# A change to a kernel

A Trainium2 kernel in raw Bass. Each change is traced through the code before it is run; then its result is given, and at the end why.

## The inputs

From the reference program:

~~~python
kernel_name = 'mk_vit_tower_d1_tok_img768_r4_c83518'
~~~

The reference program's inputs, by name, type and shape:

~~~text
x: float32 [64, 3, 224, 224]
L0_tok_W: float32 [192, 768]
L0_tok_b: float32 [192]
L0_attn_wq: float32 [192, 192]
L0_attn_bq: float32 [192]
L0_attn_wk: float32 [192, 192]
L0_attn_bk: float32 [192]
L0_attn_wv: float32 [192, 192]
L0_attn_bv: float32 [192]
L0_attn_wo: float32 [192, 192]
L0_attn_bo: float32 [192]
L0_ffn_Wg: float32 [192, 4]
L0_ffn_bg: float32 [4]
L0_ffn_W1: float32 [4, 192, 768]
L0_ffn_b1: float32 [4, 768]
L0_ffn_W2: float32 [4, 768, 192]
L0_ffn_b2: float32 [4, 192]
~~~

## The kernel

This version passes the check below. Parts that the changes do not touch are left out, as marked.

~~~python
from contextlib import ExitStack
import concourse.bass as bass
import numpy as np
from concourse import mybir
from concourse.alu_op_type import AluOpType as ALU
F32 = mybir.dt.float32
BF16 = mybir.dt.bfloat16
I32 = mybir.dt.int32
U32 = mybir.dt.uint32
ACT = mybir.ActivationFunctionType
AX = mybir.AxisListType
B, CH, IMG, PATCH = 64, 3, 224, 16
E, NH, HD = 192, 12, 16
NE, HID = 4, 768
SIDE = IMG // PATCH
TOK = SIDE * SIDE
NTOK = B * TOK
# ... lines 18 to 20 left out
GT = GI * TOK
# ... lines 22 to 24 left out
KC = E // 2
PJ = PD // 128
HG = KC // HD
HALF = GT // 2
CAP = 98 * 128
FT = 128
NFT = 102
LIST = NE * CAP + 4 * FT
FILLS = 12
ROW = E + 2
# ... lines 35 to 37 left out
NSPLIT = len(Q_PARTS)
SK = NSPLIT * HD
assert NTOK <= CAP and NTOK // FT + NE - 1 <= NFT and LIST % (128 * FILLS) == 0 and SK + 2 <= 128
# ... lines 41 to 80 left out
def body_jobs(kind):
    if kind == "prologue":
# ... lines 83 to 95 left out
KINDS = ["prologue", "first", "mid", "last", "tail"]
# ... lines 97 to 108 left out
def uses_before(kind, g, b):
    c = {k: TABLES[k][1][b] for k in KINDS}
    if kind == "prologue":
        return 0
    if kind == "first":
        return c["prologue"]
    if kind == "mid":
        return (g - 1) * c["mid"] + (c["prologue"] + c["first"])
    n = c["prologue"] + c["first"] + (NG - 2) * c["mid"]
    return n if kind == "last" else n + c["last"]
def wait(eng, sem, value):
    if not (isinstance(value, int) and value <= 0):
        eng.wait_ge(sem, value)
class Body:
    def __init__(self, kind, g, parity, earlier=None, earlier_prev=None):
        self.kind, self.g, self.parity = kind, g, parity
        self.earlier = g // 2 if earlier is None else earlier
        self.earlier_prev = (g - 1) // 2 if earlier is None else earlier_prev
        self.next = g + 1 if kind != "prologue" else 0
        self.next_par = 1 - parity if kind != "prologue" else 0
        self.steps = {"prologue": 0, "tail": 0}.get(kind, GI)
    def bank(self, i, job, arg):
        table = TABLES[self.kind][0]
        b, n = table[(i, job, arg)] if (i, job, arg) in table else table[(i - 1, job, arg)]
        return b, uses_before(self.kind, self.g, b) + n
    def jobs(self, i, slot):
        return [(j, a) for s, j, a in body_jobs(self.kind)[i] if s == slot]
    def finished(self, i, tile_of):
        prev = (tile_of == "wo" and i == 0) or (tile_of == "D" and i <= 1) or tile_of == "route"
        if self.kind == "tail":
            return NG - 1, (NG - 1) % 2, (NG - 1) // 2
        return (self.g - 1, 1 - self.parity, self.earlier_prev) if prev else (self.g, self.parity, self.earlier)
def all_bodies(eng, run):
    run(Body("prologue", 0, 0))
    run(Body("first", 0, 0))
    with eng.Fori(0, (NG - 2) // 2) as pair:
        run(Body("mid", pair * 2 + 1, 1, pair, pair))
        run(Body("mid", pair * 2 + 2, 0, pair + 1, pair))
    run(Body("last", NG - 1, 1))
    run(Body("tail", NG, 0))
def build(nc, xT, wtok, wqk, wv, wo, w1, b1, w2, btok, bqk, bv, bo, wg, bg, b2, rope_cos, rope_sin,
          ident_in, tri_in, ones_in, scan_mask, desc_in, base_in, tokid_in, tvec_in, out):
    rows_d = nc.dram_tensor("token_rows", (NTOK + 1, ROW), F32, kind="Internal").ap()
    parts_d = [nc.dram_tensor(f"parts{f}", (3, 2 * E, HALF), BF16, kind="Internal").ap() for f in range(2)]
    list_d = nc.dram_tensor("expert_lists", (LIST, 1), I32, kind="Internal").ap()
    with ExitStack() as whole:
        def sem(name):
            return whole.enter_context(nc.semaphore(name))
        def sb_in(ctx, name, shape, dt=F32):
            return ctx.enter_context(nc.sbuf_tensor(name, shape, dt))
        def sb(name, shape, dt=F32):
            return sb_in(whole, name, shape, dt)
        w1_sb = sb("w1_sb", [KC + 1, NE, 2, HID])
        w2_sb = sb("w2_sb", [128, NE, PJ, E])
        ident = sb("ident", [128, 128])
        identb = sb("identb", [128, 128], BF16)
        places = sb("places", [TP, NE])
        base_sb = sb("base_sb", [TP, NE])
        tvec = sb("tvec", [1, NFT])
        tile_expert = sb("tile_expert", [1, NFT], I32)
        tile_place = sb("tile_place", [1, NFT], I32)
        wtok_loaded = sem("wtok_loaded")
        loaded = sem("loaded")
        loaded2 = sem("loaded2")
        rows_stored = [sem(f"rows_stored{p}") for p in range(2)]
# ... lines 174 to 179 stand in the diff
        with ExitStack() as ctx:
            def s1(name, shape, dt=F32):
                return sb_in(ctx, name, shape, dt)
            wtok_sb = s1("wtok_sb", [128, PJ, E])
            wqk_sb = s1("wqk_sb", [KC + 1, 2, 2 * E])
            wv_sb = s1("wv_sb", [KC + 1, 2, E])
            wo_sb = s1("wo_sb", [KC + 1, 2, E])
            btok_sb = s1("btok_sb", [TP, E])
            wg_sb = s1("wg_sb", [TP, NE, E])
            bg_sb = s1("bg_sb", [TP, NE])
            cos_sb = s1("cos_sb", [TP, NT, 2, 4])
            sin_sb = s1("sin_sb", [TP, NT, 2, 4])
            tri = s1("tri", [TP, TP])
            ones = s1("ones", [TP, TP])
            mask_sb = s1("mask_sb", [TP, NE * NT])
            desc_sb = s1("desc_sb", [TP, NE])
            tok_now = s1("tok_now", [TP, 2, NT], I32)
            half_neg = s1("half_neg", [TP, 2])
            sentinels = s1("sentinels", [128, LIST // 128 // FILLS], I32)
            nowhere = s1("nowhere", [TP, 1], I32)
            zero_row = s1("zero_row", [1, ROW])
            x_sb = s1("x_sb", [128, NT, PJ, TP])
            h = s1("h", [TP, 2, NT, E])
            stats = s1("stats", [TP, 2, 6])
            mv = s1("mv", [TP, 2, 2])
            rstd = s1("rstd", [TP, 2, 1])
            hn = s1("hn", [TP, 2, E])
            hnT = s1("hnT", [KC + 1, 2, GT])
            qk = s1("qk", [TP, 2, 2 * E])
            rot = s1("rot", [TP, 2 * NH, 2, 4])
            qkT = s1("qkT", [KC, 4, TP])
            parts = [s1(f"part{n}", [KC, 4, GT], BF16) for n in range(3)]
            qst = s1("qst", [SK + 2, NH, GT], BF16)
            kst = s1("kst", [SK + 2, NH, GT], BF16)
            v_sb = s1("v_sb", [QC, 2, 2 * GI, NH, HD + 1])
            nmax = s1("nmax", [QC, 2, NH])
            nrest = s1("nrest", [QC, 2, NH])
            nparts = s1("nparts", [QC, 2, 2 * NH], BF16)
            nT = s1("nT", [2 * NH, TOK], BF16)
            prob = s1("prob", [QC, 4, 2, TOK])
            oT = s1("oT", [128, 3, TOK])
            rden = s1("rden", [QC, 2, NH])
            on = s1("on", [QC, 2, E])
            onT = s1("onT", [KC + 1, 2, GT])
            h2 = s1("h2", [TP, 2, NT, ROW])
            stats2 = s1("stats2", [TP, 2, 6])
            hn2 = s1("hn2", [TP, E])
            junk = s1("junk", [TP, NE, E])
            logit = s1("logit", [TP, NE, NT])
            top = s1("top", [TP, NT])
            pick = s1("pick", [TP, NE, NT])
            hot = s1("hot", [TP, NE, NT])
            seen = s1("seen", [TP, NE, NT])
            start = s1("start", [TP, NE])
            place = s1("place", [TP, NE, NT])
            place1 = s1("place1", [TP, NT])
            place_i = s1("place_i", [TP, 2, NT], I32)
            s_bank = [ctx.enter_context(nc.psum_tensor(f"s_bank{n}", [128, 512], F32)) for n in range(2)]
            st_bank = [ctx.enter_context(nc.psum_tensor(f"st_bank{n}", [128, 512], F32)) for n in range(2)]
            o_bank = ctx.enter_context(nc.psum_tensor("o_bank", [128, 512], F32))
            work = [ctx.enter_context(nc.psum_tensor(f"work{n}", [128, 512], F32)) for n in range(WORK_BANKS)]
            work_written = [sem(f"work_written{n}") for n in range(WORK_BANKS)]
            work_read = [sem(f"work_read{n}") for n in range(WORK_BANKS)]
            x_in = [sem(f"x_in{t}") for t in range(NT)]
            stats_made = sem("stats_made")
            mv_made = sem("mv_made")
            eps_added = sem("eps_added")
            rstd_made = sem("rstd_made")
            hn_made = sem("hn_made")
            rope_step = sem("rope_step")
            roped = sem("roped")
            split_step = sem("split_step")
            split_made = sem("split_made")
            parts_out = [sem(f"parts_out{f}") for f in range(2)]
            stacked = [sem(f"stacked{f}") for f in range(2)]
            s_written = sem("s_written")
            max_made = sem("max_made")
            nmax_step = sem("nmax_step")
            nparts_made = sem("nparts_made")
            shifted = sem("shifted")
            st_written = sem("st_written")
            exp_made = sem("exp_made")
            pv_written = sem("pv_written")
            o_read = sem("o_read")
            rden_made = sem("rden_made")
            h2_made = sem("h2_made")
            stats2_made = sem("stats2_made")
            mv2_made = sem("mv2_made")
            eps2_added = sem("eps2_added")
            rstd2_made = sem("rstd2_made")
            hn2_made = sem("hn2_made")
            logit_made = sem("logit_made")
            route_step = sem("route_step")
            seen_made = sem("seen_made")
            placed = sem("placed")
            o_cleared = sem("o_cleared")
            STACK_INC = 16 * 2 * NSPLIT
            HOT_STEPS, ROUTE_STEPS = 6, 11
            block = ctx.enter_context(nc.Block())
            @block.sync
            def _(sp):
                def load_x(group, t):
                    if isinstance(group, int):
                        src = xT[group * NT + t]
                    else:
                        src = xT.rearrange("(g t) p n -> g t p n", t=NT)[bass.ds(group, 1), t, :, :].rearrange(
                            "g p n -> (g p) n")
                    sp.dma_start(x_sb[:, t, :, :].rearrange("p j n -> p (j n)"), src).then_inc(x_in[t], 16)
                for t in range(2):
                    load_x(0, t)
                sp.dma_start(wtok_sb[:], wtok).then_inc(wtok_loaded, 16)
                consts = [(btok_sb, btok), (ident, ident_in), (wqk_sb[0:KC], wqk), (wqk_sb[KC:KC + 1, 1, :], bqk),
                          (cos_sb, rope_cos), (sin_sb, rope_sin), (wv_sb[0:KC], wv), (wv_sb[KC:KC + 1, 1, :], bv),
                          (wo_sb[0:KC], wo), (wo_sb[KC:KC + 1, 1, :], bo), (wg_sb, wg), (bg_sb, bg), (tri, tri_in), (ones, ones_in),
                          (mask_sb, scan_mask), (desc_sb, desc_in), (base_sb, base_in), (places, base_in),
                          (tok_now[:, 1, :], tokid_in), (tvec, tvec_in)]
                for dst, src in consts:
                    d = dst if isinstance(dst, bass.AP) else dst[tuple([slice(None)] * len(dst.shape))]
                    sp.dma_start(d, src).then_inc(loaded, 16)
# ... lines 299 to 313 stand in the diff
                    wait(sp, st_written, (group * GI + 2 * f - 2) * NH)
                    settle(sp)
                    cols = slice(f * HALF, (f + 1) * HALF)
                    wait(sp, stacked[f], group * STACK_INC)
                    for which in range(3):
                        sp.dma_start(parts_d[f][which].rearrange("(c p) t -> p c t", c=4),
                                     parts[which][:, :, cols]).then_inc(parts_out[f], 16)
                    sp.wait_ge(parts_out[f], (group + 1) * 48)
                    for n in range(NSPLIT):
                        for dst, a, which in ((qst, 0, Q_PARTS[n]), (kst, E, K_PARTS[n])):
                            sp.dma_start(dst[n * HD:(n + 1) * HD, :, cols],
                                         parts_d[f][which, a:a + E].rearrange("(h d) t -> d h t", d=HD)
                                         ).then_inc(stacked[f], 16)
                def shift(i, step):
                    b, n = step
                    sp.wait_ge(work_read[b], n + 1)
                    for s in range(2):
                        sp.dma_start(qst[SK + s:SK + s + 1, :, i * TOK:(i + 1) * TOK],
                                     nT[s * NH:(s + 1) * NH, :]
                                     ).then_inc(shifted, 16)
                def run(bd):
                    g = bd.g
                    if bd.kind == "prologue":
                        for t in range(NT):
# ... lines 338 to 343 stand in the diff
                        return
                    for i in range(GI):
                        if i == 0:
                            stack(g, 1)
                        if i == 2 and bd.kind != "last":
                            stack(g + 1, 0)
                        if i == 2 and bd.kind != "first":
                            store_rows(g - 1, 1 - bd.parity)
                        for t in A_TILES[i]:
                            if bd.kind == "last":
                                break
                            if isinstance(g, int) and g + 2 >= NG:
                                break
                            load_next(bd, i, t)
                        if not (bd.kind == "last" and i == 3):
                            shift((i + 1) % GI, bd.bank(i, "trM", 0))
                def load_next(bd, i, t):
                    b, n = bd.bank(i, "patchA", t)
                    sp.wait_ge(work_read[b], n + 1)
                    load_x(bd.next + 1, t)
                def store_rows(group, par):
                    sp.wait_ge(rstd2_made, group * NT + NT)
                    dst = (rows_d[0:NTOK].rearrange("(g t p) c -> g p t c", t=NT, p=TP)[group]
                           if isinstance(group, int) else
                           rows_d[0:NTOK].rearrange("(g t p) c -> g p t c", t=NT, p=TP)[bass.ds(group, 1)]
                           .rearrange("g p t c -> (g p) t c"))
                    sp.dma_start(dst, h2[:, par, :, :]).then_inc(rows_stored[par], 16)
                run(Body("prologue", 0, 0))
                run(Body("first", 0, 0))
                with sp.Fori(0, (NG - 2) // 2 - 1) as pair:
                    run(Body("mid", pair * 2 + 1, 1, pair, pair))
                    run(Body("mid", pair * 2 + 2, 0, pair + 1, pair))
                run(Body("mid", NG - 3, 1))
                run(Body("mid", NG - 2, 0))
                run(Body("last", NG - 1, 1))
                run(Body("tail", NG, 0))
                sp.wait_ge(rows_stored[0], 16 * (NG // 2 + 1))
                sp.wait_ge(rows_stored[1], 16 * (NG // 2 + 1))
                sp.wait_ge(loaded2, 48)
            @block.tensor
            def _(pe):
                def wait_read(bd, i, job, arg):
                    b, n = bd.bank(i, job, arg)
                    pe.wait_ge(work_read[b], n + 1)
                def begin(bd, i, job, arg):
                    b, n = bd.bank(i, job, arg)
                    wait(pe, work_read[b], n)
                    return work[b], work_written[b]
                def patchA(bd, i, t):
                    bank, written = begin(bd, i, "patchA", t)
                    pe.wait_ge(x_in[t], (bd.next + 1) * 16)
                    for j in range(PJ // 2):
                        pe.matmul(bank[0:TP, 0:E], x_sb[:, t, j, :], wtok_sb[:, j, :], start=(j == 0), stop=False)
                def patchB(bd, i, t):
                    b, _ = bd.bank(i, "patchA", t)
                    bank, written = work[b], work_written[b]
                    for j in range(PJ // 2, PJ):
                        mm = pe.matmul(bank[0:TP, 0:E], x_sb[:, t, j, :], wtok_sb[:, j, :],
                                       start=(j == 0), stop=(j == PJ - 1))
                    mm.then_inc(written, 1)
                def trH(bd, i, t):
# ... lines 405 to 411 stand in the diff
                    tp = (bd.next_par + t) % 2
                    for c in range(2):
                        mm = pe.transpose(bank[0:KC, c * TP:(c + 1) * TP], hn[:, tp, c * KC:(c + 1) * KC],
                                          ident[0:TP, 0:TP])
                    mm.then_inc(written, 1)
                def qk_product(bd, i, t):
                    bank, written = begin(bd, i, "qk", t)
                    wait_read(bd, i, "trH", t)
                    for c in range(2):
                        mm = pe.matmul(bank[0:TP, 0:2 * E], hnT[0:KC + c, c, t * TP:(t + 1) * TP],
                                       wqk_sb[0:KC + c, c, :],
                                       start=(c == 0), stop=(c == 1))
                    mm.then_inc(written, 1)
                def trQ(bd, i, t):
                    T = bd.next * NT + t
                    bank, written = begin(bd, i, "trQ", t)
                    pe.wait_ge(roped, T + 1)
                    tp = (bd.next_par + t) % 2
                    for c in range(4):
                        mm = pe.transpose(bank[0:KC, c * TP:(c + 1) * TP], qk[:, tp, c * KC:(c + 1) * KC],
                                          ident[0:TP, 0:TP])
                    mm.then_inc(written, 1)
                def v_product(bd, i, m):
                    bank, written = begin(bd, i, "V", m)
                    wait_read(bd, i, "trH", NT - 1)
                    for k in range(2):
                        for c in range(2):
                            a = (2 * m + k) * QC
                            mm = pe.matmul(bank[0:QC, k * E:(k + 1) * E], hnT[0:KC + c, c, a:a + QC],
                                           wv_sb[0:KC + c, c, :],
                                           start=(c == 0), stop=(c == 1))
                    mm.then_inc(written, 1)
                def trO(bd, i, c, image):
                    bank, written = begin(bd, i, "trO", c)
                    pe.wait_ge(o_read, (image + 1) * 3)
                    for q in range(3):
                        mm = pe.transpose(bank[0:QC, q * 128:(q + 1) * 128], oT[:, q, c * QC:(c + 1) * QC],
                                          ident[:, :])
                    mm.then_inc(written, 1)
                def trN(bd, i, image):
                    bank, written = begin(bd, i, "trN", 0)
                    wait_read(bd, i, "trO", 1)
                    for c in range(2):
                        for k in range(2):
                            mm = pe.transpose(bank[0:KC, c * TOK + k * QC:c * TOK + (k + 1) * QC],
                                              on[:, k, c * KC:(c + 1) * KC], ident[0:QC, 0:QC])
                    mm.then_inc(written, 1)
                def wo_product(bd, i, tiles, image):
                    bank, written = begin(bd, i, "wo", tiles)
                    wait_read(bd, i, "trN", 0)
                    for n, t in enumerate(tiles):
                        for c in range(2):
                            mm = pe.matmul(bank[0:TP, n * E:(n + 1) * E], onT[0:KC + c, c, t * TP:(t + 1) * TP],
                                           wo_sb[0:KC + c, c, :], start=(c == 0), stop=(c == 1))
                    mm.then_inc(written, 1)
                def trM(bd, i, image):
                    bank, written = begin(bd, i, "trM", 0)
                    pe.wait_ge(nparts_made, image + 1)
                    narrow = bank[:, :].bitcast(BF16)
                    for k in range(2):
                        mm = pe.transpose(narrow[0:2 * NH, k * QC:(k + 1) * QC],
                                          nparts[:, k, :], identb[0:QC, 0:QC])
                    mm.then_inc(written, 1)
                def route(bd, i, group):
                    bank, written = begin(bd, i, "route", 0)
                    pe.wait_ge(seen_made, group + 1)
# ... lines 478 to 480 left out
                def scores(image, i, hd):
# ... lines 482 to 488 left out
                    for k in range(2):
                        mm = pe.matmul(s_bank[hd % 2][0:QC, k * TOK:(k + 1) * TOK],
                                       qst[0:SK, hd, a + k * QC:a + (k + 1) * QC], kst[0:SK, hd, a:a + TOK],
# ... lines 492 to 496 left out
                def scores_T(image, i, hd):
# ... lines 498 to 502 left out
                    for k in range(2):
                        mm = pe.matmul(st_bank[hd % 2][0:QC, k * TOK:(k + 1) * TOK],
                                       kst[:, hd, a + k * QC:a + (k + 1) * QC], qst[:, hd, a:a + TOK],
# ... lines 506 to 542 left out
                def run(bd):
                    groups_at[0] = bd.g
                    if bd.kind == "prologue":
# ... lines 546 to 572 left out
            def _(act):
                def copy(out_, in_):
                    return act.activation(out_, in_, ACT.Copy)
                def do_jobs(bd, i, slot, image):
                    for job, arg in bd.jobs(i, slot):
# ... lines 578 to 582 left out
                        if job == "trH":
                            ins = copy(hnT[0:KC, :, arg * TP:(arg + 1) * TP],
                                       bank[0:KC, 0:2 * TP].rearrange("p (c t) -> p c t", c=2))
# ... lines 586 to 593 left out
                        elif job == "trQ":
# ... lines 595 to 599 left out
                            view = bank[0:KC, 0:4 * TP].rearrange("p (c t) -> p c t", c=4)
                            copy(qkT[:, :, :], view)
                            copy(parts[0][:, :, arg * TP:(arg + 1) * TP], view).then_inc(read, 1)
                        elif job == "trN":
                            a = ((i - 1) % GI) * TOK
                            copy(onT[0:KC, :, a:a + TOK],
                                 bank[0:KC, 0:2 * TOK].rearrange("p (c t) -> p c t", c=2)).then_inc(read, 1)
# ... lines 607 to 615 left out
                def run(bd):
                    if bd.kind == "prologue":
# ... lines 618 to 645 left out
            def _(dve):
# ... lines 647 to 675 left out
                def residual(bd, i, tiles):
                    group, par, earlier = bd.finished(i, "wo")
                    bank, read, n = reader(bd, i, "wo", tiles)
                    dve.wait_ge(rows_stored[par], 16 * (earlier + 1))
# ... lines 680 to 721 left out
                def places_of(bd, i):
                    group, par, earlier = bd.finished(i, "route")
                    n = [HOT_STEPS]
                    def step(ins):
                        n[0] += 1
                        chain(ins, route_step, group * ROUTE_STEPS + n[0])
                    bank, read, m = reader(bd, i, "route", 0)
                    step(dve.tensor_tensor(start[:, :], bank[0:TP, 0:NE], places[:, :], ALU.add))
                    dve.tensor_tensor(places[:, :], bank[0:TP, NE:2 * NE], places[:, :], ALU.add).then_inc(read, 1)
                    dve.wait_ge(read, m + 1)
                    step(dve.tensor_tensor(place[:, :, :], seen[:, :, :], over_tiles(start[:, :]), ALU.add))
                    step(dve.tensor_tensor(place[:, :, :], place[:, :, :], hot[:, :, :], ALU.mult))
                    step(dve.tensor_reduce(place1[:, :], place[:, :, :].rearrange("p e t -> p t e"), AX.X, ALU.add))
                    dve.wait_ge(listed[par], earlier * (16 * NT) + 16)
                    step(dve.tensor_scalar(tok_now[:, par, :], tok_now[:, 1 - par, :], float(GT), None, ALU.add))
                    dve.tensor_copy(place_i[:, par, :], place1[:, :]).then_inc(placed, 1)
                    assert n[0] == ROUTE_STEPS
                def row_max(image, hd):
                    H = image * NH + hd
                    dve.wait_ge(s_written, H + 1)
                    if hd == 0:
                        wait(dve, nparts_made, image)
                    dve.tensor_reduce(nmax[:, :, hd], s_bank[hd % 2][0:QC, 0:2 * TOK].rearrange(
                        "p (k t) -> p k t", k=2), AX.X, ALU.max, negate=True).then_inc(max_made, 1)
                def split_max(image):
                    dve.wait_ge(max_made, (image + 1) * NH)
                    wait(dve, shifted, image * 32)
                    chain(dve.tensor_copy(nparts[:, :, 0:NH], nmax[:, :, :]), nmax_step, 2 * image + 1)
                    chain(dve.tensor_tensor(nrest[:, :, :], nmax[:, :, :], nparts[:, :, 0:NH], ALU.subtract),
                          nmax_step, 2 * image + 2)
                    dve.tensor_copy(nparts[:, :, NH:2 * NH], nrest[:, :, :]).then_inc(nparts_made, 1)
                def do_jobs(bd, i, slot, image):
                    for job, arg in bd.jobs(i, slot):
                        if job == "stats":
                            patch(bd, i, arg)
                        elif job == "norm":
                            norm(bd, arg)
                        elif job == "divide":
                            divide(bd, i, arg, image - 1)
                        elif job == "add":
                            residual(bd, i, arg)
                        elif job == "D":
                            logits(bd, i, arg)
                        elif job == "hot":
                            hot_experts(bd, i)
                        elif job == "place":
                            places_of(bd, i)
                        elif job == "negmax":
                            split_max(image + 1)
                def run(bd):
                    if bd.kind == "prologue":
                        do_jobs(bd, 0, 0, 0)
                        for hd in range(NH):
                            row_max(0, hd)
                        do_jobs(bd, 1, 0, -1)
                        return
                    if bd.kind == "tail":
                        for i in range(len(body_jobs(bd.kind))):
                            for slot in range(NH):
                                do_jobs(bd, i, slot, B)
                        return
                    for i in range(GI):
                        image = bd.g * GI + i
                        for slot in range(NH):
                            if not (bd.kind == "last" and i == GI - 1):
                                for hd in S_HEADS[slot]:
# ... lines 788 to 794 stand in the diff
                dve.wait_ge(loaded, 16 * N_CONSTS)
                dve.tensor_copy(identb[:, :], ident[:, :]).then_inc(consts_set, 1)
                all_bodies(dve, run)
            @block.gpsimd
            def _(pool):
                def power(dst, variance, s_eps, s_done, T, n):
                    settle(pool)
                    pool.tensor_scalar(dst, variance, EPS, None, ALU.add).then_inc(s_eps, n)
                    pool.wait_ge(s_eps, T + 1)
                    pool.tensor_tensor(dst, dst, half_neg[:, 0:n], ALU.pow).then_inc(s_done, n)
                def patch(bd, t):
                    T = bd.next * NT + t
                    tp = (bd.next_par + t) % 2
                    pool.wait_ge(mv_made, T + 1)
                    wait(pool, hn_made, T - 1)
                    power(rstd[:, tp, :], mv[:, tp, 1:2], eps_added, rstd_made, T, 1)
                def rope(bd, i, t):
                    T = bd.next * NT + t
                    b, n = bd.bank(i, "qk", t)
                    pool.wait_ge(work_read[b], n + 1)
                    view = qk[:, (bd.next_par + t) % 2, :].rearrange("p (h a d) -> p h a d", a=2, d=HD // 2)
                    first = view[:, :, :, 0:4]
                    def table(x):
                        return x[:, t, :, :].unsqueeze(1).to_broadcast([TP, 2 * NH, 2, 4])
                    wait(pool, roped, T)
                    pool.tensor_tensor(rot[:, :, :, :], first, table(sin_sb), ALU.mult).then_inc(rope_step, 1)
                    pool.wait_ge(rope_step, 3 * T + 1)
                    pool.tensor_tensor(first, first, table(cos_sb), ALU.mult).then_inc(rope_step, 1)
                    pool.wait_ge(rope_step, 3 * T + 2)
                    pool.tensor_tensor(first[:, :, 0, :], first[:, :, 0, :], rot[:, :, 1, :],
                                       ALU.add).then_inc(rope_step, 1)
                    pool.wait_ge(rope_step, 3 * T + 3)
                    pool.tensor_tensor(first[:, :, 1, :], first[:, :, 1, :], rot[:, :, 0, :],
                                       ALU.add).then_inc(roped, 1)
                def split(bd, i, t):
                    T = bd.next * NT + t
                    cols = slice(t * TP, (t + 1) * TP)
                    b, n = bd.bank(i, "trQ", t)
                    pool.wait_ge(work_read[b], n + 1)
                    pool.tensor_tensor(parts[1][:, :, cols], qkT[:, :, :], parts[0][:, :, cols], ALU.subtract)
                    pool.tensor_tensor(qkT[:, :, :], qkT[:, :, :], parts[0][:, :, cols],
                                       ALU.subtract).then_inc(split_step, 1)
                    pool.wait_ge(split_step, T + 1)
                    pool.tensor_tensor(parts[2][:, :, cols], qkT[:, :, :], parts[1][:, :, cols],
                                       ALU.subtract).then_inc(split_made, 1)
                def statistics2(bd, i, tiles):
                    group, par, _ = bd.finished(i, "wo")
                    T = group * NT + tiles[-1]
                    var = h2[:, par, tiles[0]:tiles[-1] + 1, E + 1]
                    pool.wait_ge(mv2_made, T + 1)
                    power(var, var, eps2_added, rstd2_made, T, len(tiles))
                def list_tokens(bd, i):
                    group, par, _ = bd.finished(i, "route")
                    pool.wait_ge(placed, group + 1)
                    settle(pool)
                    for t in range(NT):
                        pool.indirect_dma_start(
                            out=list_d, out_offset=bass.IndirectOffsetOnAxis(
                                ap=place_i[:, par, t:t + 1].bitcast(U32), axis=0),
                            in_=tok_now[:, par, t:t + 1], in_offset=None, bounds_check=LIST - 1,
                            oob_is_err=False).then_inc(listed[par], 16)
                def do_jobs(bd, i, slot):
                    for job, arg in bd.jobs(i, slot):
                        if job == "stats":
                            patch(bd, arg)
                        elif job == "qk":
                            rope(bd, i, arg)
                        elif job == "trQ":
                            split(bd, i, arg)
                        elif job == "add":
# ... lines 865 to 887 stand in the diff
        def s2(name, shape, dt=F32):
            return sb(name, shape, dt)
        count_i = s2("count_i", [1, 3, NE], I32)
        tiles_of = s2("tiles_of", [1, NE])
        tiles_f = s2("tiles_f", [1, 2, NE])
        past = s2("past", [1, 3, NFT])
        te = s2("te", [1, 3, NFT])
        idx = s2("idx", [128, NFT], I32)
        row_idx = s2("row_idx", [128, 2], I32)
        out_idx = s2("out_idx", [128, 2], I32)
        b2_sb = s2("b2_sb", [128, NE * E])
        got = s2("got", [128, 2, ROW])
        xn = s2("xn", [128, 2, E])
        hb = s2("hb", [128, 4, E])
        xnT = s2("xnT", [KC + 1, 2, 2, FT])
        act_h = s2("act_h", [128, 2, HID])
        hT = s2("hT", [128, PJ, FT])
        y = s2("y", [128, 2, E])
        h_bank = [whole.enter_context(nc.psum_tensor(f"h_bank{n}", [128, 2, 512], F32)) for n in range(2)]
        x_bank = whole.enter_context(nc.psum_tensor("x_bank", [128, 512], F32))
        t_bank = [whole.enter_context(nc.psum_tensor(f"t_bank{n}", [128, 512], F32)) for n in range(2)]
        y_bank = whole.enter_context(nc.psum_tensor("y_bank", [128, 512], F32))
        table_step = sem("table_step")
        table_made = sem("table_made")
        ones_set = sem("ones_set")
        b2_loaded = sem("b2_loaded")
        idx_in = [sem(f"idx_in{n}") for n in range(4)]
        row_idx_made = sem("row_idx_made")
        out_idx_made = sem("out_idx_made")
        gathered = [sem(f"gathered{p}") for p in range(2)]
        xn_made = sem("xn_made")
        hb_made = sem("hb_made")
        xT_written = sem("xT_written")
        xT_read = sem("xT_read")
        h_written = sem("h_written")
        gelu_made = sem("gelu_made")
        hT_written = sem("hT_written")
        hT_read = sem("hT_read")
        y_written = sem("y_written")
        y_made = sem("y_made")
        scattered = [sem(f"scattered{p}") for p in range(2)]
        def all_tiles(eng, run):
            for t in (0, 1):
                run(t, t, 0)
            with eng.Fori(0, (NFT - 6) // 4) as m:
                for j in range(2, 6):
                    run(m * 4 + j, j % 4, m + j // 4)
            for t in range(NFT - 4, NFT):
                run(t, t % 4, t // 4)
        def has_next(t, ahead=1):
            return not (isinstance(t, int) and t + ahead >= NFT)
        def has_former(t):
            return not (isinstance(t, int) and t == 0)
        def column(a, t):
            return a[:, t:t + 1] if isinstance(t, int) else a[:, bass.ds(t, 1)]
        def at(table, t):
            return table[0:1, t:t + 1] if isinstance(t, int) else table[0:1, bass.ds(t, 1)]
        block = whole.enter_context(nc.Block())
        @block.sync
        def _(sp):
            sp.dma_start(b2_sb[:], b2).then_inc(b2_loaded, 16)
            sp.wait_ge(table_made, 1)
            def run(t, slot, q):
                if not (isinstance(t, int) and t < 4):
                    sp.wait_ge(idx_in[slot], q * 16)
                place = sp.value_load(at(tile_place, t), min_val=0, max_val=LIST - FT)
                sp.dma_start(column(idx, t), list_d[bass.ds(place, FT), :]).then_inc(idx_in[slot], 16)
            for t in range(4):
                run(t, t, 0)
            with sp.Fori(1, NFT // 4) as m:
# ... lines 958 to 962 left out
        def _(pool):
            def gather(t, slot, q):
# ... lines 965 to 974 left out
                pool.indirect_dma_start(out=got[:, par, :], out_offset=None, in_=rows_d,
                                        in_offset=bass.IndirectOffsetOnAxis(
                                            ap=row_idx[:, par:par + 1].bitcast(U32), axis=0),
                                        bounds_check=NTOK, oob_is_err=False).then_inc(gathered[par], 16)
            def scatter(t, slot, k):
# ... lines 980 to 987 left out
                pool.indirect_dma_start(out=out,
                                        out_offset=bass.IndirectOffsetOnAxis(
                                            ap=out_idx[:, par:par + 1].bitcast(U32), axis=0),
                                        in_=y[:, par, :], in_offset=None, bounds_check=NTOK - 1,
                                        oob_is_err=False).then_inc(scattered[par], 16)
# ... lines 993 to 1004 left out
        def _(pe):
# ... lines 1006 to 1009 left out
            def tr_x(t, par):
                pe.wait_ge(xn_made, t + 1)
                wait(pe, xT_read, t)
                for c in range(2):
                    mm = pe.transpose(x_bank[0:KC, c * FT:(c + 1) * FT], xn[:, par, c * KC:(c + 1) * KC],
                                      ident[:, :])
                mm.then_inc(xT_written, 1)
            def up(t, par, e):
                pe.wait_ge(xT_read, t + 1)
                wait(pe, gelu_made, t - 1)
                for f in range(2):
                    for c in range(2):
                        rows = KC + c
                        mm = pe.matmul(h_bank[par][:, f, 0:HID // 2], xnT[0:rows, par, c, :],
                                       w1_sb[0:rows, bass.ds(e, 1), c, f * (HID // 2):(f + 1) * (HID // 2)]
# ... lines 1025 to 1034 left out
            def down(t, e):
                wait(pe, y_made, t)
                for j in range(PJ):
                    if j % 3 == 0:
                        pe.wait_ge(hT_read, 2 * t + 1 + j // 3)
                    mm = pe.matmul(y_bank[:, 0:E], hT[:, j, :],
                                   w2_sb[:, bass.ds(e, 1), j, :].rearrange("p e n -> p (e n)"),
# ... lines 1042 to 1059 left out
        def _(act):
            act.wait_ge(ones_set, 1)
            def read_x(t, par):
                act.wait_ge(xT_written, t + 1)
                wait(act, h_written, t - 1)
                act.activation(xnT[0:KC, par, :, :], x_bank[0:KC, 0:2 * FT].rearrange("p (c t) -> p c t", c=2),
# ... lines 1066 to 1077 left out
        def _(dve):
# ... lines 1079 to 1105 left out
            dve.memset(xnT[KC:KC + 1, :, :, :], 1.0).then_inc(ones_set, 1)
            def read_row(t, slot, k, e):
# ... lines 1108 to 1113 left out
                dve.tensor_tensor(hb[:, slot, :], got[:, par, 0:E], b2_sb[:, bass.ds(e * E, E)],
# ... lines 1115 to 1145 left out
N_CONSTS = 20
def kernel(x, L0_tok_W, L0_tok_b, L0_attn_wq, L0_attn_bq, L0_attn_wk, L0_attn_bk, L0_attn_wv, L0_attn_bv,
# ... lines 1148 to 1155 left out
    tokens = np.asarray(x).reshape(B, CH, SIDE, PATCH, SIDE, PATCH).transpose(0, 2, 4, 1, 3, 5).reshape(NTOK, PD)
# ... lines 1157 to 1165 left out
    arrays = dict(
        xT=tokens.reshape(NTOK // TP, TP, PJ, 128).transpose(0, 3, 2, 1).reshape(NTOK // TP, 128, PJ * TP),
# ... lines 1168 to 1171 left out
        w1=np.asarray(L0_ffn_W1).reshape(NE, 2, KC, HID).transpose(2, 0, 1, 3),
        b1=np.asarray(L0_ffn_b1).reshape(1, NE, HID),
        w2=np.asarray(L0_ffn_W2).reshape(NE, PJ, 128, E).transpose(2, 0, 1, 3),
# ... lines 1175 to 1197 left out
    args["out"] = nc.dram_tensor("out_dram", (NTOK, E), F32, kind="ExternalOutput").ap()
# ... lines 1199 to 1201 left out
~~~

## The check

Each version is built for the chip and then run in the instruction-level simulator with its race detector on. The run must end, and the outputs must be finite and agree with the reference within bounds. A version can fail by a data race, a semaphore race, a deadlock, NaN or inf, wrong values, a read of memory that it has not written, or a refusal by the build. The simulator fills memory that was never written with NaN and refuses most reads of bytes that still belong to an earlier tile.

## Change 1, to the kernel above

~~~diff
--- before.py
+++ after.py
@@ -174,6 +174,7 @@
         filled = sem("filled")
         listed = [sem(f"listed{p}") for p in range(2)]
         consts_set = sem("consts_set")
+        pool_set = sem("pool_set")
         waits_passed = sem("waits_passed")
         def settle(eng):
             eng.sem_inc(waits_passed, 1)
@@ -299,15 +300,16 @@
                 assert len(consts) == N_CONSTS
                 for t in range(2, NT):
                     load_x(0, t)
-                sp.dma_start(w1_sb[0:KC], w1).then_inc(loaded2, 16)
-                sp.dma_start(w1_sb[KC:KC + 1, :, 1, :], b1).then_inc(loaded2, 16)
-                sp.dma_start(w2_sb[:], w2).then_inc(loaded2, 16)
-                sp.wait_ge(consts_set, 9)
-                for f in range(FILLS):
-                    sp.dma_start(list_d.rearrange("(f p n) o -> f p (n o)", f=FILLS, p=128)[f],
-                                 sentinels[:]).then_inc(filled if f else rows_stored[0], 16)
-                sp.wait_ge(filled, 16 * (FILLS - 1))
-                sp.dma_start(rows_d[NTOK:NTOK + 1, :], zero_row[:]).then_inc(rows_stored[1], 16)
+                def prepare_phase2():
+                    sp.dma_start(w1_sb[0:KC], w1).then_inc(loaded2, 16)
+                    sp.dma_start(w1_sb[KC:KC + 1, :, 1, :], b1).then_inc(loaded2, 16)
+                    sp.dma_start(w2_sb[:], w2).then_inc(loaded2, 16)
+                    sp.wait_ge(consts_set, 5)
+                    for f in range(FILLS):
+                        sp.dma_start(list_d.rearrange("(f p n) o -> f p (n o)", f=FILLS, p=128)[f],
+                                     sentinels[:]).then_inc(filled if f else rows_stored[0], 16)
+                    sp.wait_ge(filled, 16 * (FILLS - 1))
+                    sp.dma_start(rows_d[NTOK:NTOK + 1, :], zero_row[:]).then_inc(rows_stored[1], 16)
                 def stack(group, f):
                     wait(sp, split_made, group * NT + (4 if f == 0 else 7))
                     settle(sp)
@@ -338,6 +340,7 @@
                             load_next(bd, 0, t)
                         stack(0, 0)
                         shift(0, bd.bank(1, "trM", 0))
+                        prepare_phase2()
                         return
                     if bd.kind == "tail":
                         store_rows(NG - 1, (NG - 1) % 2)
@@ -405,7 +408,7 @@
                     T = bd.next * NT + t
                     if bd.kind == "prologue" and t == 0:
                         pe.wait_ge(loaded, 16 * N_CONSTS)
-                        pe.wait_ge(consts_set, 9)
+                        pe.wait_ge(consts_set, 5)
                         pe.wait_ge(o_cleared, 1)
                     bank, written = begin(bd, i, "trH", t)
                     pe.wait_ge(hn_made, T + 1)
@@ -788,7 +791,6 @@
                                     row_max(image + 1, hd)
                             do_jobs(bd, i, slot, image)
                 dve.memset(o_bank[:, :], 0.0).then_inc(o_cleared, 1)
-                dve.memset(kst[SK:SK + 2, :, :], 1.0).then_inc(consts_set, 1)
                 dve.memset(hnT[KC:KC + 1, :, :], 1.0).then_inc(consts_set, 1)
                 dve.memset(onT[KC:KC + 1, :, :], 1.0).then_inc(consts_set, 1)
                 dve.memset(v_sb[:, :, :, :, HD:HD + 1].rearrange("p a b h o -> p (a b h) o"), 1.0).then_inc(consts_set, 1)
@@ -865,23 +867,30 @@
                             statistics2(bd, i, arg)
                         elif job == "list":
                             list_tokens(bd, i)
+                def prepare_lists():
+                    for par in range(2):
+                        pool.indirect_dma_start(
+                            out=list_d, out_offset=bass.IndirectOffsetOnAxis(ap=nowhere[:, :].bitcast(U32), axis=0),
+                            in_=nowhere[:, :], in_offset=None, bounds_check=LIST - 1,
+                            oob_is_err=False).then_inc(listed[par], 16)
+                    pool.wait_ge(rows_stored[0], 16)
+                    pool.wait_ge(filled, 16 * (FILLS - 1))
                 def run(bd):
                     for i in range(len(body_jobs(bd.kind))):
                         for slot in range(NH):
                             do_jobs(bd, i, slot)
-                pool.memset(half_neg[:, :], -0.5).then_inc(consts_set, 1)
-                pool.memset(zero_row[:, :], 0.0).then_inc(consts_set, 1)
-                pool.memset(nowhere[:, :], LIST).then_inc(consts_set, 1)
-                pool.memset(sentinels[:, :], NTOK).then_inc(consts_set, 1)
+                    if bd.kind == "prologue":
+                        prepare_lists()
+                pool.memset(half_neg[:, :], -0.5).then_inc(pool_set, 1)
+                pool.memset(zero_row[:, :], 0.0).then_inc(pool_set, 1)
+                pool.memset(nowhere[:, :], LIST).then_inc(pool_set, 1)
+                pool.memset(sentinels[:, :], NTOK).then_inc(pool_set, 1)
+                pool.wait_ge(pool_set, 4)
+                pool.memset(kst[SK:SK + 2, :, :], 1.0).then_inc(consts_set, 1)
                 pool.wait_ge(loaded, 16 * N_CONSTS)
-                pool.wait_ge(consts_set, 9)
-                for par in range(2):
-                    pool.indirect_dma_start(
-                        out=list_d, out_offset=bass.IndirectOffsetOnAxis(ap=nowhere[:, :].bitcast(U32), axis=0),
-                        in_=nowhere[:, :], in_offset=None, bounds_check=LIST - 1,
-                        oob_is_err=False).then_inc(listed[par], 16)
-                pool.wait_ge(rows_stored[0], 16)
-                pool.wait_ge(filled, 16 * (FILLS - 1))
+                pool.wait_ge(consts_set, 5)
+                pool.wait_ge(loaded, 16 * N_CONSTS)
+                pool.wait_ge(consts_set, 5)
                 all_bodies(pool, run)
                 pool.wait_ge(listed[0], 16 * NT * (NG // 2) + 16)
                 pool.wait_ge(listed[1], 16 * NT * (NG // 2) + 16)
~~~

### Trace

1. The diff, hunk by hunk.
 - A new semaphore `pool_set`.
 - SP: the `w1_sb`/`w2_sb` loads, the `list_d` fills and the `rows_d` zero row move into `prepare_phase2()`, and its wait becomes `consts_set` 5.
 - SP prologue: `prepare_phase2()` is called after `shift(0, ...)`.
 - PE: `trH` waits for `consts_set` 5.
 - DVE: the memset of `kst[SK:SK+2]` goes.
 - Pool: dummy scatters and the waits on `rows_stored[0]` and `filled` move into `prepare_lists()`, called at the end of the prologue body. Four memsets increment `pool_set`, and a `kst` memset on Pool increments `consts_set`.

2. Counts of `consts_set`. Before, DVE gave `kst`, `hnT`, `onT`, `v_sb` and `identb` (5) and Pool gave 4, so 9. Now DVE gives 4 and Pool gives one, `pool.memset(kst[SK:SK + 2, :, :], 1.0).then_inc(consts_set, 1)`. The total is 5, and every printed wait asks for 5. Since 5 is the whole total, no subset of increments can meet it. `pool_set` gets 4 increments and its only wait is for 4. Lines of ACT and part of DVE are left out; no printed wait for 9 remains.

3. Do the four Pool memsets still reach their readers, now that they do not count in `consts_set`? `pool.wait_ge(pool_set, 4)` stands before the `kst` memset, so the fifth increment of `consts_set` follows completion of all four. SP reads `sentinels` and `zero_row` after `sp.wait_ge(consts_set, 5)`, so the chain is closed. `half_neg` is read by Pool's own `power`, after `pool_set` 4. `nowhere` is read by the dummy scatters, on Pool after the same wait. The Trainium skill's GPSIMD page says consecutive Pool instructions are no barrier between the Q7 cores; here a semaphore wait stands between the memsets and their readers.

4. `kst` rows SK and SK+1. The writer is now Pool, the memory is SBUF, the dtype is bf16 and the instruction is a memset, which GpSimd runs; no PSUM operand appears. The partition range is the one DVE used. The reader is `scores_T`, with `kst[:, hd, ...]` over SK+2 rows. PE passes `consts_set` 5 in the prologue's `trH` at t=0, ahead of any score. The DMA in `stack` writes `dst[n * HD:(n + 1) * HD]`, rows 0 to SK-1 only, so the two writers are disjoint. Ordered.

5. Start-up deadlock? Pool waits for `loaded` 320 and `consts_set` 5. The `consts` list has 20 entries, all issued by SP before any SP wait, so 320 is reached. DVE's `identb` waits for `loaded` only. Pool's `kst` memset comes before its `loaded` wait. PE needs these plus `o_cleared`. No cycle; the second pair of identical Pool waits passes at once.

6. Can the moved block on SP hang the prologue? SP order is now: x loads, constants, `load_next` for each tile, `stack(0, 0)`, `shift`, then `prepare_phase2`.
 - `load_next` needs `work_read` of `patchA`.
 - `stack(0, 0)` needs `split_made` 4 from Pool's prologue jobs.
 - `shift` needs `work_read` of `trM`, behind `nparts_made` and the scores of image 0.
 Does any of these need Pool past its prologue? `prepare_lists()` stands after all of Pool's prologue jobs, so `split` and `rope` are done before Pool blocks on `rows_stored[0]` 16 and `filled` 176. SP then needs only `consts_set` 5, long met, and its own DMAs. The printed DVE prologue calls jobs and `row_max` only; `patch` is left out. No cycle is seen.

7. After the prologue: DVE in "first" may run `residual` for group 0, which waits for `rows_stored[0]` 16*(0+1)=16. The fill with f=0 gives it, issued by SP before its first-body work. Group 1 has parity 1 and waits for `rows_stored[1]` 16, given by the zero row. Both come without Pool.

8. Could a different increment meet Pool's `rows_stored[0]` 16? The other incrementer is `store_rows(0, 0)`, which waits for `rstd2_made` NT. Those come from `statistics2` on Pool, after `prepare_lists` has passed its wait. So the first 16 are always fill 0. For `rows_stored[1]`, the next increment is `store_rows(1, 1)`, which needs group 1's `h2`, and DVE's `residual` waits for 16 before writing that. The end counts `16 * (NG // 2 + 1)` are unchanged: one extra DMA per parity.

9. Is `list_d` safe, with fills issued later? Real scatters are in `list_tokens`, later on Pool than `pool.wait_ge(rows_stored[0], 16)` (fill 0) and `filled` 176 (fills 1 to 11). Together these cover all twelve fills. The dummy scatters may overlap the fills, as fills and dummies wait for nothing of each other; but their index is `LIST` with `bounds_check=LIST - 1` and `oob_is_err=False`, so they touch no row.

10. `listed`: each dummy adds 16. DVE's `places_of` for group 0 waits for `listed[0]` 0+16, and `list_tokens` waits for `placed`, so the dummy's 16 is counted before any real scatter adds. For parity 1 the same order holds. In a middle trip, earlier=k asks for k*16*NT+16, as many as issued.

11. Phase 2 inputs: `w1_sb`, `w2_sb` and the zero row of `rows_d` are now loaded later. SP ends the block with `sp.wait_ge(loaded2, 48)` and the wait on `rows_stored[1]`, so they have landed before the phase 2 block. Three DMAs of 16 make 48. `w1_sb` and `w2_sb` lie in `whole`, so no phase 1 buffer shares their bytes.

12. Do later DMAs on Pool and SP still inherit the early waits? In the prologue `power` calls `settle(pool)` after them, before the dummies; `list_tokens` settles after the fill waits; `stack` settles on SP. One more semaphore counts against the 256 on the core, of which some are reserved.

13. Weighing: no count is off and no reader loses its writer. The riskiest new access is SP's read of `sentinels` through a semaphore Pool no longer increments per memset; `pool.wait_ge(pool_set, 4)` ahead of the `kst` memset closes it. The residual risk is a left-out wait for 9. The forecast is a pass.

Verdict before the run: it passes the check (chance of passing: 88 in 100).

### Result

The version passed the check.

## Why change 1 passed

A near version failed with a data race:

~~~text
RaceCondition: Serialization hazard (Pool instruction with Q7 core 0 writing SBUF partitions 96-111 then Pool instruction with Q7 core 6 writing SBUF partitions 96-111): the earlier instruction is Pool instruction #5 and engine Pool is only synchronized with Pool instructions through #4 when the current instruction issues; two Q7 cores both reading, or both writing, the same 16 SBUF partitions at the same time can corrupt data and hang the Pool engine (seen on trn2 hardware). Make the Pool engine wait for the earlier instruction's completion before it issues the current one.
Earlier instruction:
[cut]
~~~

From that version to this one:

~~~diff
--- before.py
+++ after.py
@@ -175,4 +175,5 @@
         listed = [sem(f"listed{p}") for p in range(2)]
         consts_set = sem("consts_set")
+        pool_set = sem("pool_set")
         waits_passed = sem("waits_passed")
         def settle(eng):
@@ -304,5 +305,5 @@
                     sp.dma_start(w1_sb[KC:KC + 1, :, 1, :], b1).then_inc(loaded2, 16)
                     sp.dma_start(w2_sb[:], w2).then_inc(loaded2, 16)
-                    sp.wait_ge(consts_set, 9)
+                    sp.wait_ge(consts_set, 5)
                     for f in range(FILLS):
                         sp.dma_start(list_d.rearrange("(f p n) o -> f p (n o)", f=FILLS, p=128)[f],
@@ -408,5 +409,5 @@
                     if bd.kind == "prologue" and t == 0:
                         pe.wait_ge(loaded, 16 * N_CONSTS)
-                        pe.wait_ge(consts_set, 9)
+                        pe.wait_ge(consts_set, 5)
                         pe.wait_ge(o_cleared, 1)
                     bank, written = begin(bd, i, "trH", t)
@@ -881,11 +882,14 @@
                     if bd.kind == "prologue":
                         prepare_lists()
+                pool.memset(half_neg[:, :], -0.5).then_inc(pool_set, 1)
+                pool.memset(zero_row[:, :], 0.0).then_inc(pool_set, 1)
+                pool.memset(nowhere[:, :], LIST).then_inc(pool_set, 1)
+                pool.memset(sentinels[:, :], NTOK).then_inc(pool_set, 1)
+                pool.wait_ge(pool_set, 4)
                 pool.memset(kst[SK:SK + 2, :, :], 1.0).then_inc(consts_set, 1)
-                pool.memset(half_neg[:, :], -0.5).then_inc(consts_set, 1)
-                pool.memset(zero_row[:, :], 0.0).then_inc(consts_set, 1)
-                pool.memset(nowhere[:, :], LIST).then_inc(consts_set, 1)
-                pool.memset(sentinels[:, :], NTOK).then_inc(consts_set, 1)
                 pool.wait_ge(loaded, 16 * N_CONSTS)
-                pool.wait_ge(consts_set, 9)
+                pool.wait_ge(consts_set, 5)
+                pool.wait_ge(loaded, 16 * N_CONSTS)
+                pool.wait_ge(consts_set, 5)
                 all_bodies(pool, run)
                 pool.wait_ge(listed[0], 16 * NT * (NG // 2) + 16)
~~~

The easiest place to break was the memset moved from DVE to Pool, `pool.memset(kst[SK:SK + 2, :, :], 1.0)`. It is the one setup memset on Pool that starts at partition SK instead of 0. Q7 cores are counted from an operand's start partition, so core 0 handles it, on the 16 partitions that core 6 handles in an instruction starting at 0.

The near version issued this memset first, with `half_neg`, `zero_row`, `nowhere` and `sentinels` directly behind it. Its message names "Q7 core 0 writing SBUF partitions 96-111 then Pool instruction with Q7 core 6 writing SBUF partitions 96-111", with Pool synchronized only through #4 while the earlier instruction is #5. The cut message does not name the pair. The earlier instruction is the `kst` memset, the only one of the five that does not start at partition 0; the later one is likely `half_neg`, the next behind it.

Here the four memsets, all starting at partition 0, come first and count in `pool_set`. `pool.wait_ge(pool_set, 4)` then holds the `kst` memset until all four are complete. Behind it, `pool.wait_ge(consts_set, 5)` includes that memset's own increment, so it is complete before `all_bodies(pool, run)` issues Pool work starting at partition 0.

The deciding rule comes from the message: two cores must not write the same 16 partitions unordered. The Trainium skill's GPSIMD page agrees that consecutive Pool instructions are no barrier between cores. The five increments of `consts_set` match every printed wait.

On a chip. No chip run of this version is shown, and a pass in the simulator leaves that open.

The trace in hindsight. Step 3 decided it by singling out `pool.wait_ge(pool_set, 4)`, but for the readers of the memset buffers. Steps 4 and 13 missed its main work: keeping two cores off the same partitions. Step 4 checked only that "The partition range is the one DVE used", not which cores serve that range.

Step 7 is false: "Both come without Pool". SP reaches the fills only after `stack(0, 0)`, which waits for `split_made` 4 from Pool, and after `sp.wait_ge(consts_set, 5)`, which cannot pass without the increment of Pool's `kst` memset. No cycle follows, because Pool gives both before `prepare_lists()`.

The pass settles the doubt over a left-out wait for 9 and the left-out `patch` in step 6, in the simulator only.

To carry over: when a memset on a partition slice moves to Pool, check the start partition of what the Pool compute instructions before and after it write: where starts differ and the written partitions overlap by number, a completion wait or an explicit drain must stand between them even if the buffers differ.
